# A change to a kernel

A Trainium2 kernel in raw Bass. Each change is traced through the code before it is run; then its result is given, and at the end why.

## The inputs

From the reference program:

~~~python
kernel_name = 'mk_flamingo_gated_d1_seqx_r8_07eef5'
~~~

The reference program's inputs, by name, type and shape:

~~~text
x: float32 [4, 256, 256]
ctx_512: float32 [4, 1601, 64]
g_xattn: float32 [1]
g_ffn: float32 [1]
L0_xattn_Wq: float32 [2048, 256]
L0_xattn_w_kc_q: float32 [16, 128, 192]
L0_xattn_w_kc_kv: float32 [16, 128, 64]
L0_xattn_W_qr: float32 [16, 192, 64]
L0_xattn_W_kr: float32 [16, 64, 64]
L0_xattn_Wo: float32 [256, 2048]
L0_ffn_w1: float32 [1024, 256]
L0_ffn_g1: float32 [256]
L0_ffn_w2: float32 [1024, 256]
L0_ffn_g2: float32 [256]
L0_ffn_w3: float32 [256, 1024]
L0_ffn_g3: float32 [1024]
~~~

## The kernel

This version passes the check below. Parts that the changes do not touch are left out, as marked.

~~~python
from contextlib import ExitStack
import numpy as np
import concourse.bass as bass
from concourse import mybir
F32 = mybir.dt.float32
F32R = mybir.dt.float32r
BF16 = mybir.dt.bfloat16
ALU = mybir.AluOpType
ACT = mybir.ActivationFunctionType
AX = mybir.AxisListType
P = 128
BATCH, SEQ, DIM = 4, 256, 256
TOK = BATCH * SEQ
NT = TOK // P
L, DC = 1601, 64
HEADS, HK, DCQ, R = 16, 128, 192, 64
HP = HEADS // 2
FF = 1024
CH = 124
NC = -(-L // CH)
LAST = L - CH * (NC - 1)
LE = L + 1
GROUPS = (NC + 1) // 2
COLS = 2 * SEQ
MAXW = [402, 400, 400, 400]
MAXO = [0, 402, 802, 1202]
KB = 96
LN_EPS, RMS_EPS = 1e-5, 1e-8
MAGIC = 12582912.0
ATANH_HALF = 0.5493061443340549
MAX_AT = [(k, i) for k in range(6) for i in range(3)][:16]
RING_ITEMS = 18
def rows(c):
    return LAST if c == NC - 1 else CH
def chunks_of(k):
    return [c for c in (2 * k, 2 * k + 1) if c < NC]
def flamingo_block(nc, x, ctx_in, cos_in, sin_in, wq, kcqT, wqr, wkrT, kckv, woT, w1, w2, w3,
                   g1, g2, g3, gx, gf, ident_in, out):
    with ExitStack() as stack:
        def sb(name, shape, dt=F32):
            return stack.enter_context(nc.sbuf_tensor(name, shape, dt))
        def sem(name):
            return stack.enter_context(nc.semaphore(name))
        ps = stack.enter_context(nc.psum_tensor("ps", [P, 8, 512], F32))
# ... lines 45 to 51 left out
        A_all = sb("A_all", [P, HP, 512])
        A_high = sb("A_high", [P, 2, 2, P], F32R)
        A_low = sb("A_low", [P, 2, 2, P], F32R)
# ... lines 55 to 65 left out
        gains12 = sb("gains12", [P, 2, DIM])
        x_sb = A_all[:, HP // 2:, :].rearrange("p a n -> p (a n)").rearrange("p (t d) -> p t d", t=NT)
        stats = sb("stats", [P, NT, 6])
        mv = sb("mv", [P, NT, 2])
        rs = sb("rs", [P, 8, NT])
        gates = sb("gates", [P, 2])
        mul12 = sb("mul12", [P, 2, NT])
        back12 = sb("back12", [P, 2, NT])
        wq_sb = ctxT[:, 0:4, :].rearrange("p a t -> p (a t)").rearrange("p (h c) -> p h c", h=HEADS)
        kcqT_sb = ctxT[0:96, 4:8, :].rearrange("p a t -> p (a t)").rearrange("p (q h k) -> p q h k", q=2, h=HEADS)
        flat = prob[:, :, :].rearrange("p a t -> p (a t)")
        wqr_sb = flat[0:96, 0:2048].rearrange("p (q h r) -> p q h r", q=2, h=HEADS)
        wkrT_sb = flat[0:64, 2048:3072].rearrange("p (h d) -> p h d", h=HEADS)
        flat2 = psumrow[:, :, :].rearrange("p a t -> p (a t)")
        m1T = flat2[0:64, 0:1024].rearrange("p (s h k) -> p s h k", s=2, h=4)
        m2 = flat2[:, 1024:2048].rearrange("p (h e d) -> p h e d", h=8, e=2)
        scratch = sb("scratch", [P, 7168])
        cos_sb = scratch[0:CH, 0:832].rearrange("p (c d) -> p c d", c=NC)
        sin_sb = scratch[0:CH, 832:1664].rearrange("p (c d) -> p c d", c=NC)
        rot = scratch[0:CH, 1664:2496].rearrange("p (c d) -> p c d", c=NC)
        khl = scratch[0:CH, 2560:2560 + 2 * 1664].rearrange("p (s c e d) -> p s c e d", s=2, c=NC, e=2)
        xn = prob[:, 3, :].rearrange("p (t d) -> p t d", d=DIM)
        woT_sb = ctxT[:, 4:8, :].rearrange("p a t -> p (a t)").rearrange("p (h o) -> p h o", h=HEADS)
        kckv_sb = scratch[:, 6144:7168].rearrange("p (h d) -> p h d", h=HEADS)
        B_all = sb("B_all", [P, HP, DIM])
        rot_pool = B_all[0:CH, :, :].rearrange("p a o -> p (a o)")[:, 0:832].rearrange("p (c d) -> p c d", c=NC)
        raw = [scratch[:, o:o + 2048] for o in (0, 2048, 4096)]
        g1_b, g2_b, g3_b = gains12[:, 0, :], gains12[:, 1, :], flat[:, 3072:4096]
        A_flat = A_all[:, :, :].rearrange("p a n -> p (a n)")
        tern = [scratch[:, o:o + 1024].bitcast(BF16) for o in (6144, 0, 1024)]
        q3T = A_flat[:, 2048:3072].bitcast(BF16).rearrange("p (s c k) -> p s c k", s=2, c=8)
        y_sb = scratch[:, 2048:4096].rearrange("p (t d) -> p t d", t=NT)
        ag = A_flat.rearrange("p (t i d) -> p t i d", t=NT, i=2)
        qT12 = scratch[:, 4096:6144].bitcast(BF16).rearrange("p (j k) -> p j k", j=4)
        q12 = flat2[:, 0:2048].bitcast(BF16).rearrange("p (t i d) -> p t i d", t=NT, i=2)
        o_sb = A_flat[:, 3072:3584].rearrange("p (s d) -> p s d", s=2)
# ... lines 102 to 108 left out
        one = sb("one", [P, 96])
# ... lines 110 to 116 left out
        fold_in = sem("fold_in")
# ... lines 118 to 143 left out
        setup_drained = sem("setup_drained")
# ... lines 145 to 186 left out
        SETUP_BANKS = (0, 1, 2, 3, 6, 7)
# ... lines 188 to 200 left out
        def _(sp):
            sp.dma_start(x_sb, x.rearrange("(t p) d -> p t d", p=P)).then_inc(x_in, 16)
            sp.dma_start(ident[:], ident_in).then_inc(ident_loaded, 16)
            sp.dma_start(cos_sb, cos_in).then_inc(tables_in, 16)
            sp.dma_start(sin_sb, sin_in).then_inc(tables_in, 16)
            sp.wait_ge(kv_cleared, 1)
            def load_ctx(b):
                sp.dma_start(kv[:, b, 0:NC - 1, :],
                             ctx_in[b, 0:CH * (NC - 1), :].rearrange("(c p) d -> p c d", p=CH)).then_inc(ctx_loaded[b], 16)
                sp.dma_start(kv[0:LAST, b, NC - 1, :], ctx_in[b, CH * (NC - 1):L, :]).then_inc(ctx_loaded[b], 16)
            load_ctx(0)
            sp.dma_start(kcqT_sb, kcqT).then_inc(fold_in, 16)
            sp.dma_start(wqr_sb, wqr).then_inc(fold_in, 16)
            sp.dma_start(wkrT_sb, wkrT).then_inc(fold_in, 16)
            load_ctx(1)
            sp.dma_start(wq_sb, wq).then_inc(wq_in, 16)
            load_ctx(2)
            load_ctx(3)
            sp.dma_start(kckv_sb, kckv).then_inc(fold_out_in, 16)
            sp.dma_start(gates[:, 0:1], gx.partition_broadcast(P)).then_inc(gates_in, 16)
            sp.dma_start(gates[:, 1:2], gf.partition_broadcast(P)).then_inc(gates_in, 16)
            sp.dma_start(g1_b, g1.partition_broadcast(P)).then_inc(gains_in, 16)
            sp.dma_start(g2_b, g2.partition_broadcast(P)).then_inc(gains_in, 16)
            sp.wait_ge(setup_filled, last_fold1 + 1)
            sp.dma_start(woT_sb, woT).then_inc(fold_out_in, 16)
            sp.wait_ge(setup_filled, item_no[("keys", BATCH - 1, 3)] + 1)
            sp.dma_start(raw[0], w1).then_inc(late_in, 16)
            sp.dma_start(raw[1], w2).then_inc(late_in, 16)
            sp.dma_start(raw[2], w3).then_inc(late_in, 16)
            sp.wait_ge(tern_ready, 2)
            sp.dma_start(y_sb, x.rearrange("(t p) d -> p t d", p=P)).then_inc(x_again, 16)
            sp.wait_ge(den_ready, 4 * HP)
            sp.dma_start(g3_b, g3.partition_broadcast(P)).then_inc(g3_in, 16)
            for t in range(NT):
                sp.wait_ge(y_out, t + 1)
                sp.dma_start(out[t * P:(t + 1) * P, :], o_sb[:, t % 2, :]).then_inc(stored[t % 2], 16)
            for i in range(2):
                sp.wait_ge(stored[i], 16 * NT // 2)
        def project_queries(pe, hp, b, item, staged):
            if staged is not None:
                pe.wait_ge(a_split, staged)
            if not isinstance(item, int) or item > 1:
                pe.wait_ge(ring_drained, item - 1)
            for h in range(2):
                for c in range(2):
                    xh, xl = xhT[:, c, b * SEQ:(b + 1) * SEQ], xlT[:, 2 * b:2 * b + 2, c, :]
                    for i, (a, x_part) in enumerate(((A_high, xh), (A_high, xl), (A_low, xh))):
                        last = nc.tensor.matmul(ps[:, 4, h * SEQ:(h + 1) * SEQ], a[:, c, h, :], x_part,
                                                start=(h == 0 and c == 0 and i == 0),
                                                stop=(c == 1 and i == 2), skip_group_check=True)
            last.then_inc(ring_filled, 1)
        def max_scores(pe, b, n, item):
            t, w = divmod(n, 4)
            j = 1 + n
            if not isinstance(item, int) or item > 1:
                pe.wait_ge(ring_drained, item - 1)
            nc.tensor.matmul(ps[:, 4 + j % 2, 0:MAXW[w]], qA[:, b % 2, t * P:(t + 1) * P],
                             kA[:, b, MAXO[w]:MAXO[w] + MAXW[w]], start=True, stop=True).then_inc(ring_filled, 1)
        def bias_rows(pe, unit, item):
            pe.wait_ge(m_split, unit + 1)
            pe.wait_ge(ring_drained, item - 1)
            for t in range(4):
                last = nc.tensor.matmul(ps[64:67, 5, t * P:(t + 1) * P], mparts[:, t, 0:3], identb[:],
                                        start=(t == 0), stop=True, skip_group_check=True)
            last.then_inc(ring_filled, 1)
        def take_queries(dve, b, unit, item, link):
            dve.wait_ge(ring_filled, item + 1)
            nc.vector.tensor_copy(qA[:, b % 2, :], ps[:, 4, :]).then_inc(q_ready, 1)
            dve.wait_ge(q_ready, unit + 1)
            nc.vector.tensor_tensor(qB[0:DC, b % 2, :], ps[0:DC, 4, :], qA[0:DC, b % 2, :].bitcast(F32),
                                    ALU.subtract).then_inc(ring_drained, 1)
        def take_max(dve, n, item):
            t, w = divmod(n, 4)
            dve.wait_ge(ring_filled, item + 1)
            nc.vector.reduce_max(mx16[:, t, w:w + 1], ps[:, 4 + (1 + n) % 2, 0:MAXW[w]], AX.X).then_inc(ring_drained, 1)
        def split_max(dve, drained, link):
            dve.wait_ge(ring_drained, drained)
            link(nc.vector.tensor_reduce(mx[:], mx16[:], AX.X, ALU.max, negate=True))
            link(nc.vector.tensor_copy(mparts[:, :, 0], mx[:]))
            link(nc.vector.tensor_tensor(mrest[:], mx[:], mparts[:, :, 0], ALU.subtract))
            link(nc.vector.tensor_copy(mparts[:, :, 1], mrest[:]))
            nc.vector.tensor_tensor(mparts[:, :, 2], mrest[:], mparts[:, :, 1], ALU.subtract).then_inc(m_split, 1)
        def take_bias(dve, b, item):
            dve.wait_ge(ring_filled, item + 1)
            nc.vector.tensor_copy(qB[64:67, b % 2, :], ps[64:67, 5, :]).then_inc(ring_drained, 1)
        NORM_AT = [8, 9, 10, 11, 12]
        UNIT_LINKS = 4 + 1
        class Links:
            def __init__(self, eng, s, base=0):
                self.eng, self.s, self.base, self.n = eng, s, base, 0
            def __call__(self, ins):
                self.n += 1
                ins.then_inc(self.s, 1)
                self.eng.wait_ge(self.s, self.base + self.n)
        def rotate(eng, engine, b, rot, link):
            eng.wait_ge(ctx_loaded[b], 32)
            half = DC // 2
            k0 = kv[:, b, :, :]
            link(engine.tensor_tensor(rot[:, :, 0:half], k0[:, :, half:DC], sin_sb[:, :, 0:half], ALU.mult))
            link(engine.tensor_tensor(rot[:, :, half:DC], k0[:, :, 0:half], sin_sb[:, :, half:DC], ALU.mult))
            link(engine.tensor_tensor(k0, k0, cos_sb, ALU.mult))
            return engine.tensor_tensor(k0, k0, rot, ALU.add)
        def keys_b(eng, engine, b):
            eng.wait_ge(setup_drained, item_no[("keys", b, 3)] + 1)
            engine.tensor_copy(kB[0:DC, b, 0:L], kA[0:DC, b, 0:L].bitcast(F32)).then_inc(keysB_ready, 1)
        def row_stats(dve, link, src, n):
            for t in range(NT):
                last = nc.vector.bn_stats(stats[:, t, :], src[:, t, :])
            link(last)
            for t in range(NT):
# ... lines 311 to 321 left out
        UPB = lambda t, i, half: 4 * (t % 2) + 2 * i + half
        W_BANK = 2 * (20 % 2) + 1
        Y_AT = [(0, 2), (1, 2), (2, 2), (4, 2), (5, 2)]
        def weight_sums(pe):
            pe.wait_ge(s_part, 6)
            nc.tensor.matmul(ps[:, W_BANK, 0:6], ones[:], one[:, 48:54], start=True, stop=True).then_inc(s_all, 1)
        def attention_out(pe, t):
            if t % 2 == 0 and t < 6:
                pe.wait_ge(norm_done, 4 * HP - 3 + t // 2)
            if t == 0:
                pe.wait_ge(ring_drained, 18 * (4 * HP - 1) + 17)
            if t == 1:
                pe.wait_ge(ring_drained, 18 * (4 * HP - 1) + 18)
            if t >= 2:
                pe.wait_ge(y_done, t - 1)
# ... lines 337 to 340 left out
        def most_of_output(pe, t):
            pe.wait_ge(y_done, t - 1)
            for hp in range(HP - 1):
                nc.tensor.matmul(ps[:, 4 + t % 2, 0:DIM], ctxT[:, hp, t * P:(t + 1) * P], B_all[:, hp, :],
                                 start=(hp == 0), stop=False)
        def rest_of_output(pe):
            pe.wait_ge(norm_done, 4 * HP)
            for t in (6, 7):
                nc.tensor.matmul(ps[:, 4 + t % 2, 0:DIM], ctxT[:, HP - 1, t * P:(t + 1) * P], B_all[:, HP - 1, :],
                                 start=False, stop=True).then_inc(y_filled, 1)
        def feed_forward_pe(pe):
            def turn_rows(t, bank, half):
                pe.wait_ge(q12_ready, t + 1)
                for i in range(2):
                    for c in range(2):
                        j = 4 * half + 2 * i + c
                        last = nc.tensor.transpose(psb[:, bank, j * P:(j + 1) * P], q12[:, t, i, c * P:(c + 1) * P], identb[:])
                last.then_inc(qT_filled, 1)
# ... lines 359 to 403 left out
        def weight_logarithms(act):
            act.wait_ge(ln_in, 1)
            nc.scalar.activation(one[:, 16:24], one[:, 8:16], ACT.Ln).then_inc(ln_out, 1)
        def roots(act, n):
            act.wait_ge(var_ready, n)
            nc.scalar.activation(rs[:, 1, :], rs[:, 0, :], ACT.Sqrt).then_inc(sqrt_ready, 1)
        def feed_forward_act(act):
            def copy_turned(t, bank):
                act.wait_ge(qT_filled, t + 2)
                nc.scalar.activation(qT12[:, :, t * P:(t + 2) * P].rearrange("p j (h k) -> p h j k", h=2),
                                     psb[:, bank, :].rearrange("p (h j k) -> p h j k", h=2, j=4),
                                     ACT.Copy).then_inc(qT_ready, 2)
            for t in (0, 2):
                copy_turned(t, t // 2)
            roots(act, 3)
            def square(t):
                act.wait_ge(h_done, t + 1)
                if t:
                    act.wait_ge(sq_done, t)
                nc.scalar.activation(junk, h_sb[:, t % 2, :], ACT.Square, accum_out=one[:, 64 + t:65 + t]).then_inc(sq_done, 1)
# ... lines 424 to 439 left out
            for t in range(NT):
                act.wait_ge(q3T_filled, t + 1)
                if t >= 2:
                    act.wait_ge(down_filled, t - 1)
                nc.scalar.activation(q3T[:, t % 2, :, :].rearrange("p c k -> p (c k)"), psb[:, t % 2, :], ACT.Copy).then_inc(q3T_ready, 1)
        def absolute_sum(act, piece):
            if piece == 0:
# ... lines 447 to 463 left out
            def extra(n):
                if n in (0, 1):
                    if n == 0:
                        dve.wait_ge(late_in, 48)
                    cols = slice(n * 1024, (n + 1) * 1024)
                    nc.vector.tensor_scalar(tern[w][:, cols], raw[w][:, cols], one[:, 40 + w:41 + w], None,
                                            ALU.is_lt).then_inc(below_ready, 1)
                if n in (3, 5, 7, 14):
                    q = (3, 5, 7, 14).index(n)
                    dve.wait_ge(below_ready, 2 * w + 1 + q // 2)
                    cols = slice(q * 512, (q + 1) * 512)
                    ins = nc.vector.scalar_tensor_tensor(tern[w][:, cols], raw[w][:, cols], one[:, 36 + w:37 + w],
                                                         tern[w][:, cols], ALU.is_gt, ALU.subtract)
                    if q == 3:
                        ins.then_inc(tern_ready, 1)
            return extra
        def arctanh(dve, link):
            dve.wait_ge(ln_out, 1)
            link(nc.vector.tensor_tensor(one[:, 24:27], one[:, 16:19], one[:, 20:23], ALU.subtract))
            link(nc.vector.tensor_scalar(one[:, 24:27], one[:, 24:27], 0.5, None, ALU.mult))
            nc.vector.tensor_tensor(one[:, 32:35], one[:, 8:11], one[:, 12:15], ALU.mult).then_inc(tanh_in, 1)
        def arctanh_step(dve, link):
            dve.wait_ge(tanh_in, 1)
            link(nc.vector.reciprocal(one[:, 32:35], one[:, 32:35]))
            dve.wait_ge(tanh_out, 1)
            link(nc.vector.tensor_tensor(one[:, 28:31], one[:, 4:7], one[:, 28:31], ALU.subtract))
            link(nc.vector.tensor_tensor(one[:, 28:31], one[:, 28:31], one[:, 32:35], ALU.mult))
            link(nc.vector.tensor_tensor(one[:, 32:35], one[:, 24:27], one[:, 28:31], ALU.add))
        def row_scales(link, root, amax, gain, mul, back):
            link(nc.vector.tensor_tensor(back, root, amax, ALU.mult))
            link(nc.vector.tensor_scalar(back, back, 1e-4, 1.0 / 127.0, ALU.max, ALU.mult))
            link(nc.vector.reciprocal(mul, back))
            nc.vector.tensor_tensor(back, back, gain, ALU.mult)
            link(nc.vector.tensor_tensor(mul, mul, root, ALU.mult))
        def attention_rows(dve, link, lo, hi):
            tiles = range(lo, hi)
            for t in tiles:
# ... lines 501 to 522 left out
            link(last)
        def quantise_rows(dve, link, lo, hi, n):
            link(nc.vector.tensor_scalar(rs[:, 5, :], mv[:, :, 1], LN_EPS, RMS_EPS, ALU.add, ALU.mult))
            link(nc.vector.tensor_tensor(rs[:, 5, :], rs[:, 5, :], mv[:, :, 1], ALU.add))
# ... lines 527 to 536 left out
        def feed_forward_dve(dve, link):
            attention_rows(dve, link, 6, 8)
            quantise_rows(dve, link, 4, 8, 3)
            for t in range(NT):
                dve.wait_ge(up_filled, 2 * t + 2)
                dve.wait_ge(silu_done, t + 1)
                if t >= 2:
                    dve.wait_ge(sq_done, t - 1)
                    dve.wait_ge(hg_done, t - 1)
                nc.vector.scalar_tensor_tensor(h_sb[:, t % 2, :],
                                               ps[:, UPB(t, 1, 0):UPB(t, 1, 0) + 2, :].rearrange("p a n -> p (a n)"),
                                               back12[:, 1, t:t + 1], up[:, t % 2, :], ALU.mult, ALU.mult).then_inc(h_done, 1)
                if t:
                    dve.wait_ge(hg_done, t)
                    nc.vector.tensor_reduce(one[:, 47 + t:48 + t], hg[:, t - 1, :], AX.X, ALU.max, apply_absolute_value=True)
            dve.wait_ge(h_done, NT)
            link(nc.vector.tensor_tensor(hg[:, NT - 1, :], h_sb[:, (NT - 1) % 2, :], g3_b, ALU.mult))
            link(nc.vector.tensor_reduce(one[:, 47 + NT:48 + NT], hg[:, NT - 1, :], AX.X, ALU.max, apply_absolute_value=True))
            dve.wait_ge(sq_done, NT)
            link(nc.vector.tensor_scalar(rs[:, 6, :], one[:, 64:72], 1.0 / FF, None, ALU.mult))
            inverse_root(dve, link, rs[:, 6, :], RMS_EPS, 4)
            row_scales(link, rs[:, 4, :], one[:, 48:56], one[:, 34:35].to_broadcast([P, NT]), rs[:, 6, :], rs[:, 7, :])
            nc.vector.tensor_scalar(rs[:, 7, :], rs[:, 7, :], one[:, 45:46], None, ALU.mult).then_inc(scale3_ready, 1)
            dve.wait_ge(scale3_ready, 1)
            def result(t):
                dve.wait_ge(down_filled, t + 1)
                if t >= 2:
                    dve.wait_ge(stored[t % 2], 16 * (t // 2))
                nc.vector.scalar_tensor_tensor(o_sb[:, t % 2, :], ps[:, 2 + t % 2, 0:DIM], rs[:, 7, t:t + 1],
                                               y_sb[:, t, :], ALU.mult, ALU.add).then_inc(y_out, 1)
            for t in range(NT):
                if t == 0:
                    link(nc.vector.tensor_scalar(hg[:, t, :], hg[:, t, :], rs[:, 6, t:t + 1], MAGIC, ALU.mult, ALU.add))
                else:
                    dve.wait_ge(scaled, t)
                nc.vector.tensor_scalar(q3[t], hg[:, t, :], MAGIC, 127.0, ALU.subtract, ALU.min).then_inc(q3_ready, 1)
                if t >= 2:
                    result(t - 2)
            result(NT - 2)
            result(NT - 1)
        def feed_forward_pool(pool):
            pool.wait_ge(g3_in, 16)
            for t in range(NT - 1):
                pool.wait_ge(h_done, t + 1)
                nc.gpsimd.tensor_tensor(hg[:, t, :], h_sb[:, t % 2, :], g3_b, ALU.mult).then_inc(hg_done, 1)
            pool.wait_ge(scale3_ready, 1)
            for t in range(1, NT):
                nc.gpsimd.tensor_scalar(hg[:, t, :], hg[:, t, :], rs[:, 6, t:t + 1], MAGIC, ALU.mult, ALU.add).then_inc(scaled, 1)
        @block.tensor
        def _(pe):
# ... lines 587 to 600 left out
            def room(n):
                if n >= 6:
                    pe.wait_ge(setup_drained, n - 5)
                    if items[n - 6][0] == "x":
                        pe.wait_ge(x_split, items[n - 6][1] + 1)
            pe.wait_ge(ident_loaded, 16)
            for it in order:
# ... lines 608 to 613 left out
                if it[0] == "x":
                    pe.wait_ge(xn_ready, it[1] // 2 + 1)
                    for j in range(4):
                        t, c = 2 * it[1] + j // 2, j % 2
                        last = nc.tensor.transpose(ps[:, bank, j * P:(j + 1) * P],
                                                   xn[:, t % 4, c * P:(c + 1) * P], ident[:])
                elif it[0] == "keys":
                    _, b, i = it
                    pe.wait_ge(keys_split, b + 1)
                    for j, c in enumerate(range(4 * i, min(4 * i + 4, NC))):
                        last = nc.tensor.transpose(ps[:, bank, j * CH:j * CH + rows(c)],
                                                   khl[0:rows(c), b % 2, c, :, :].rearrange("p e d -> p (e d)"),
                                                   ident[0:rows(c), 0:rows(c)])
                elif it[0] == "fold1":
                    g = it[1]
                    pe.wait_ge(fold_in, 48)
                    for h in range(4):
                        for q in range(2):
                            last = nc.tensor.matmul(ps[0:R, bank, h * P:(h + 1) * P], wqr_sb[:, q, 4 * g + h, :],
                                                    kcqT_sb[:, q, 4 * g + h, :], start=(h == 0 and q == 0), stop=(q == 1),
                                                    skip_group_check=True)
                elif it[0] == "fold2":
                    g = it[1]
                    pe.wait_ge(setup_drained, item_no[("fold1", g)] + 1)
                    for h in range(4):
                        last = nc.tensor.matmul(ps[:, bank, h * DC:(h + 1) * DC], m1T[:, g % 2, h, :],
                                                wkrT_sb[:, 4 * g + h, :], start=(h == 0), stop=True, skip_group_check=True)
                elif it[0] == "fold_out":
                    pe.wait_ge(fold_out_in, 32)
                    for j in range(2):
                        for h in range(2):
                            head = 2 * (2 * it[1] + j) + h
                            last = nc.tensor.matmul(ps[64 * h:64 * h + 64, bank, j * DIM:(j + 1) * DIM],
                                                    kckv_sb[:, head, :], woT_sb[:, head, :],
                                                    start=(j == 0), stop=True, skip_group_check=True)
                else:
                    _, g, c = it
                    pe.wait_ge(setup_drained, item_no[("fold2", g)] + 1)
                    pe.wait_ge(wq_in, 16)
                    for h in range(4):
                        last = nc.tensor.matmul(ps[:, bank, h * P:(h + 1) * P], wq_sb[:, 4 * g + h, c * P:(c + 1) * P],
                                                m2[:, 4 * (g % 2) + h, :, :].rearrange("p e d -> p (e d)"),
                                                start=(h == 0), stop=True, skip_group_check=True)
                last.then_inc(setup_filled, 1)
            pe.wait_ge(setup_drained, len(items))
            pe.wait_ge(const_set, 3)
            pe.wait_ge(ones_set, 1)
            def weighted_sum(hp, b, k):
                u, G = 4 * hp + b, 28 * hp + 7 * b + k
                pe.wait_ge(exp_done, G + 1)
                if k == 0 and not (isinstance(hp, int) and hp == 0 and b < 2):
                    pe.wait_ge(norm_done, u - 1)
                for c in chunks_of(k):
                    for h in range(2):
                        last = nc.tensor.matmul(ps[64 * h:64 * h + 64, 6 + b % 2, 0:SEQ], kv[0:rows(c), b, c, :],
                                                prob[0:rows(c), (7 * b + k) % 4, (c % 2) * COLS + h * SEQ:(c % 2) * COLS + (h + 1) * SEQ],
                                                start=(c == 0), stop=(c == NC - 1))
                    if c == chunks_of(k)[-1]:
                        last.then_inc(pv_done, 1)
            def denominators(hp, b):
                u = 4 * hp + b
                pe.wait_ge(den_summed, u + 1)
                for h in range(2):
                    last = nc.tensor.matmul(ps[64 * h:64 * h + 64, 6 + b % 2, SEQ:2 * SEQ], ones[0:CH, 0:DC],
                                            psumrow[0:CH, b % 2, h * SEQ:(h + 1) * SEQ], start=True, stop=True)
                last.then_inc(den_ready, 1)
            def unit(hp, b, has_prev=True, has_next=True, has_after=True, extra=None):
                u = 4 * hp + b
                prev = (hp, b - 1) if b else (hp - 1, 3)
                nb = (b + 1) % 4
                item = 72 * hp + 18 * (b + 1)
                for k in range(GROUPS):
                    def slot(i, k=k):
                        if has_prev and (k, i) == (2, 2):
                            denominators(*prev)
                        if has_next and (k, i) in MAX_AT:
                            n = MAX_AT.index((k, i))
                            if n == 0:
                                pe.wait_ge(q_ready, u + 2)
                            max_scores(pe, nb, n, item + 1 + n)
                        if has_next and (k, i) == (6, 1):
                            bias_rows(pe, u + 1, item + 17)
                        if has_after and (k, i) == (6, 1):
                            project_queries(pe, hp, (b + 2) % 4, item + 18, hp + 2 if b == 2 else None)
                        if extra:
                            extra(k, i)
                    G = 28 * hp + 7 * b + k
                    if not (isinstance(hp, int) and G < 2):
                        pe.wait_ge(exp_done, G - 1)
                    for c in chunks_of(k):
                        o = ps[0:rows(c), 2 * ((7 * b + k) % 2) + c % 2, :]
                        nc.tensor.matmul(o, kA[:, b, c * CH:c * CH + rows(c)], qA[:, b % 2, :], start=True, stop=False)
                    slot(0)
                    if k == 0:
                        pe.wait_ge(ring_drained, 72 * hp + 18 * b + 18)
                        if isinstance(hp, int) and hp == 0:
                            pe.wait_ge(keysB_ready, b + 1)
                    for c in chunks_of(k):
                        o = ps[0:rows(c), 2 * ((7 * b + k) % 2) + c % 2, :]
                        last = nc.tensor.matmul(o, kB[:, b, c * CH:c * CH + rows(c)], qB[:, b % 2, :], start=False, stop=True)
                    last.then_inc(scores_ready, 1)
                    slot(1)
# ... lines 716 to 720 left out
            def sum_slots(b):
                def extra(k, i):
                    if (b, k, i) == (2, 6, 2):
                        weight_sums(pe)
                    if (b, k, i) == (3, 0, 2):
                        pe.wait_ge(s_copied, 1)
                return extra
            def output_slots(k, i):
                if (k, i) in Y_AT:
                    attention_out(pe, 1 + Y_AT.index((k, i)))
            def first_output(k, i):
                if (k, i) == (6, 2):
                    attention_out(pe, 0)
            for b in range(4):
                unit(0, b, has_prev=b > 0, extra=sum_slots(b))
            with pe.Fori(1, HP - 1) as hp:
                for b in range(4):
                    unit(hp, b)
            for b in range(4):
                unit(HP - 1, b, has_next=b < 3, has_after=b < 2,
                     extra={2: first_output, 3: output_slots}.get(b))
            weighted_sum(HP - 1, 3, GROUPS - 1)
            most_of_output(pe, 6)
            denominators(HP - 1, 3)
            feed_forward_pe(pe)
        @block.scalar
        def _(act):
            def stage(hp):
                nc.scalar.activation(A_high[:].rearrange("p c h n -> p (c h n)"), A_all[:, hp, :] if isinstance(hp, int)
                                     else A_all[:, bass.ds(hp, 1), :].rearrange("p a n -> p (a n)"),
                                     ACT.Copy).then_inc(a_staged, 1)
            roots(act, 1)
            link = Links(act, act_chain)
            for n, it in enumerate(items):
                act.wait_ge(setup_filled, n + 1)
                bank = SETUP_BANKS[n % 6]
                if it[0] == "x":
                    last = nc.scalar.activation(
                        xhT[:, :, 2 * it[1] * P:(2 * it[1] + 2) * P].rearrange("p c (t k) -> p t c k", t=2),
                        ps[:, bank, :].rearrange("p (t c k) -> p t c k", t=2, c=2), ACT.Copy)
                elif it[0] == "keys":
                    _, b, i = it
                    w = sum(rows(c) for c in range(4 * i, min(4 * i + 4, NC)))
                    last = nc.scalar.activation(kA[:, b, 4 * i * CH:4 * i * CH + w], ps[:, bank, 0:w], ACT.Copy)
                    if i == 0:
                        link(last)
                        last = nc.scalar.activation(kA[:, b, L:LE], ps[:, bank, 0:1], ACT.Copy)
                elif it[0] == "fold1":
                    last = nc.scalar.activation(m1T[:, it[1] % 2, :, :], ps[0:R, bank, :].rearrange("p (h k) -> p h k", h=4),
                                                ACT.Copy)
                elif it[0] == "fold2":
                    g = it[1]
                    src = ps[:, bank, 0:4 * DC].rearrange("p (h d) -> p h d", h=4)
                    link(nc.scalar.activation(m2[:, 4 * (g % 2):4 * (g % 2) + 4, 0, :], src, ACT.Copy))
                    last = nc.scalar.activation(m2[:, 4 * (g % 2):4 * (g % 2) + 4, 1, :], src, ACT.Copy)
                elif it[0] == "fold_out":
                    if it[1] == 0:
                        act.wait_ge(rotated, 2)
                    last = nc.scalar.activation(B_all[:, 2 * it[1]:2 * it[1] + 2, :],
                                                ps[:, bank, :].rearrange("p (a o) -> p a o", a=2), ACT.Copy)
                else:
                    _, g, c = it
                    last = nc.scalar.activation(
                        A_all[:, 2 * g:2 * g + 2, c * 256:(c + 1) * 256],
                        ps[:, bank, :].rearrange("p (a n) -> p a n", a=2), ACT.Copy)
                last.then_inc(setup_drained, 1)
                if it == ("fold3", 0, 1):
                    act.wait_ge(setup_drained, n + 1)
                    stage(0)
            act.wait_ge(gates_in, 32)
            nc.scalar.activation(one[:, 44:46], gates[:], ACT.Tanh).then_inc(gate_tanh, 1)
            def unit(hp, b, has_next):
                for k in range(GROUPS):
                    G = 28 * hp + 7 * b + k
                    act.wait_ge(scores_ready, G + 1)
                    if not (isinstance(hp, int) and G < 4):
                        act.wait_ge(pv_done, G - 3)
                        j = 7 * b + k - 4
# ... lines 799 to 825 left out
        def _(dve):
# ... lines 827 to 833 left out
            row_stats(dve, link, x_sb, 1)
            def normalised(half):
                if half:
                    dve.wait_ge(setup_filled, item_no[("x", 1)] + 1)
                for t in range(4 * half, 4 * half + 4):
                    last = nc.vector.tensor_scalar(xn[:, t % 4, :], x_sb[:, t, :], mv[:, t, 0:1], rs[:, 4, t:t + 1],
                                                   ALU.subtract, ALU.mult)
                last.then_inc(xn_ready, 1)
            def split_keys(b):
# ... lines 843 to 845 left out
                if b >= 2:
                    dve.wait_ge(setup_filled, item_no[("keys", b - 2, 3)] + 1)
                link(nc.vector.tensor_copy(khl[:, b % 2, :, 0, :].bitcast(F32R), k0))
                nc.vector.tensor_tensor(khl[:, b % 2, :, 1, :].bitcast(F32R), k0, khl[:, b % 2, :, 0, :],
                                        ALU.subtract).then_inc(keys_split, 1)
            def split_x(i):
                n = item_no[("x", i)]
                dve.wait_ge(setup_drained, n + 1)
                nc.vector.tensor_tensor(xlT[:, 2 * i:2 * i + 2, :, :],
                                        ps[:, SETUP_BANKS[n % 6], :].rearrange("p (t c k) -> p t c k", t=2, c=2),
                                        xhT[:, :, 2 * i * P:(2 * i + 2) * P].bitcast(F32).rearrange("p c (t k) -> p t c k", t=2),
                                        ALU.subtract).then_inc(x_split, 1)
            def split_A(pair):
                dve.wait_ge(a_staged, pair + 1)
                whole = (A_all[:, pair, :] if isinstance(pair, int)
                         else A_all[:, bass.ds(pair, 1), :].rearrange("p a n -> p (a n)"))
                nc.vector.tensor_tensor(A_low[:].rearrange("p c h n -> p (c h n)"), whole,
                                        A_high[:].bitcast(F32).rearrange("p c h n -> p (c h n)"),
                                        ALU.subtract).then_inc(a_split, 1)
            normalised(0)
            dve.wait_ge(tables_in, 32)
            link(rotate(dve, nc.vector, 0, rot, link))
            split_x(0)
            split_x(1)
            split_keys(0)
            normalised(1)
            split_x(2)
            split_x(3)
            split_keys(1)
            split_A(0)
            link(rotate(dve, nc.vector, 2, rot, link))
            take_queries(dve, 0, 0, 0, link)
            for n in range(16):
# ... lines 879 to 883 left out
            take_queries(dve, 1, 1, 18, link)
            def unit(hp, b, link, has_prev=True, has_next=True, has_after=True, extra=None, has_next_pair=True):
                u = 4 * hp + b
                prev = (hp, b - 1) if b else (hp - 1, 3)
# ... lines 888 to 902 left out
            def normalise(dve, hp, b, link, piece):
# ... lines 904 to 912 left out
                else:
                    dst = (ctxT[:, hp, b * SEQ:(b + 1) * SEQ] if isinstance(hp, int)
                           else ctxT[:, bass.ds(hp, 1), b * SEQ:(b + 1) * SEQ].rearrange("p a n -> p (a n)"))
                    nc.vector.tensor_tensor(dst, ps[:, 6 + b % 2, 0:SEQ], recip[:], ALU.mult).then_inc(norm_done, 1)
            unit(0, 0, link, has_prev=False)
            unit(0, 1, link)
# ... lines 919 to 930 left out
            arctanh(dve, link)
            unit(HP - 1, 2, link, has_after=False, has_next_pair=False)
            arctanh_step(dve, link)
            attention_rows(dve, link, 0, 2)
            for piece in range(5):
                normalise(dve, HP - 1, 2, link, piece)
            attention_rows(dve, link, 2, 4)
            quantise_rows(dve, link, 0, 4, 2)
            attention_rows(dve, link, 4, 6)
            for piece in range(5):
                normalise(dve, HP - 1, 3, link, piece)
            feed_forward_dve(dve, link)
        @block.gpsimd
        def _(pool):
            nc.gpsimd.memset(kv[:, :, NC - 1, :], 0.0).then_inc(kv_cleared, 1)
            pool.wait_ge(kv_cleared, 1)
            nc.gpsimd.memset(kB[64:KB, :, :].bitcast(F32), 1.0).then_inc(ones_set, 1)
            pool.wait_ge(ones_set, 1)
            pool.wait_ge(tables_in, 32)
            for b in (1, 3):
                rotate(pool, nc.gpsimd, b, rot_pool, Links(pool, pool_chain, 3 * (b // 2))).then_inc(rotated, 1)
                pool.wait_ge(rotated, b // 2 + 1)
            for b in range(BATCH):
                keys_b(pool, nc.gpsimd, b)
            def unit(hp, b):
                u = 4 * hp + b
                acc = psumrow[0:CH, b % 2, :]
                first = isinstance(hp, int) and hp == 0
                for k in range(1, GROUPS):
                    G = 28 * hp + 7 * b + k
                    n, w = (CH, 2 * COLS) if k < GROUPS - 1 else (LAST, COLS)
                    pool.wait_ge(exp_done, G + 1)
                    cur = prob[0:n, (7 * b + k) % 4, 0:w]
                    if k == 1:
                        if not (first and b < 2):
                            pool.wait_ge(den_ready, u - 1)
                        prv = prob[0:n, (7 * b) % 4, 0:w]
                    else:
                        pool.wait_ge(p_summed, 24 * hp + 6 * b + k - 1)
                        prv = acc[0:n, 0:w]
                    nc.gpsimd.tensor_tensor(acc[0:n, 0:w], prv, cur, ALU.add).then_inc(p_summed, 1)
                pool.wait_ge(p_summed, 24 * hp + 6 * b + 6)
                nc.gpsimd.tensor_tensor(acc[:, 0:COLS], acc[:, 0:COLS], acc[:, COLS:2 * COLS], ALU.add).then_inc(den_summed, 1)
            for b in range(4):
                unit(0, b)
            with pool.Fori(1, HP) as hp:
                for b in range(4):
                    unit(hp, b)
            feed_forward_pool(pool)
def _rope_tables(length, dim):
    inv = np.float32(1.0) / np.power(np.float32(10000.0), np.arange(0, dim, 2, dtype=np.float32) / np.float32(dim))
    freqs = np.arange(length, dtype=np.float32)[:, None] * inv[None, :]
    sin, cos = np.repeat(np.sin(freqs), 2, -1), np.repeat(np.cos(freqs), 2, -1)
    sin[:, :dim // 2] = -sin[:, :dim // 2]
    out = []
    for t in (cos, sin):
        t = np.concatenate([t, np.zeros((NC * CH - length, dim), np.float32)])
        out.append(np.ascontiguousarray(t.reshape(NC, CH, dim).transpose(1, 0, 2)))
    return out
def kernel(**inputs):
    import concourse.bacc as bacc
    from concourse.bass_utils import run_bass_kernel_spmd
    a = {k: np.asarray(v) for k, v in inputs.items()}
    cos, sin = _rope_tables(L, DC)
    lay = {
        "x": a["x"].reshape(TOK, DIM),
        "ctx": a["ctx_512"],
        "cos": cos,
        "sin": sin,
        "wq": a["L0_xattn_Wq"].reshape(HEADS, HK, DIM).transpose(1, 0, 2),
        "kcqT": a["L0_xattn_w_kc_q"].reshape(HEADS, HK, 2, 96).transpose(3, 2, 0, 1),
        "wqr": a["L0_xattn_W_qr"].reshape(HEADS, 2, 96, R).transpose(2, 1, 0, 3),
        "wkrT": a["L0_xattn_W_kr"].transpose(2, 0, 1),
        "kckv": a["L0_xattn_w_kc_kv"].transpose(1, 0, 2),
        "woT": a["L0_xattn_Wo"].reshape(DIM, HEADS, HK).transpose(2, 1, 0),
        "w1": a["L0_ffn_w1"].reshape(FF, 2, P).transpose(2, 1, 0).reshape(P, 2 * FF),
        "w2": a["L0_ffn_w2"].reshape(FF, 2, P).transpose(2, 1, 0).reshape(P, 2 * FF),
        "w3": a["L0_ffn_w3"].reshape(DIM, 8, P).transpose(2, 1, 0).reshape(P, 8 * DIM),
        "g1": a["L0_ffn_g1"],
        "g2": a["L0_ffn_g2"],
        "g3": a["L0_ffn_g3"],
        "gx": a["g_xattn"],
        "gf": a["g_ffn"],
        "ident": np.eye(P, dtype=np.float32),
    }
    nc = bacc.Bacc("TRN2", target_bir_lowering=False, num_devices=1)
    arrays, args = {}, []
    for name, v in lay.items():
        arrays[f"in_{name}"] = np.ascontiguousarray(v)
        args.append(nc.dram_tensor(f"in_{name}", v.shape, F32, kind="ExternalInput").ap())
    args.append(nc.dram_tensor("out_0", (TOK, DIM), F32, kind="ExternalOutput").ap())
    flamingo_block(nc, *args)
    r = run_bass_kernel_spmd(nc, [arrays], core_ids=[0])
    return r.results[0]["out_0"].reshape(BATCH, SEQ, DIM)
~~~

## The check

Each version is built for the chip and then run in the instruction-level simulator with its race detector on. The run must end, and the outputs must be finite and agree with the reference within bounds. A version can fail by a data race, a semaphore race, a deadlock, NaN or inf, wrong values, a read of memory that it has not written, or a refusal by the build. The simulator fills memory that was never written with NaN and refuses most reads of bytes that still belong to an earlier tile.

## Change 1, to the kernel above

~~~diff
--- before.py
+++ after.py
@@ -75,13 +75,13 @@
         kcqT_sb = ctxT[0:96, 4:8, :].rearrange("p a t -> p (a t)").rearrange("p (q h k) -> p q h k", q=2, h=HEADS)
         flat = prob[:, :, :].rearrange("p a t -> p (a t)")
         wqr_sb = flat[0:96, 0:2048].rearrange("p (q h r) -> p q h r", q=2, h=HEADS)
-        wkrT_sb = flat[0:64, 2048:3072].rearrange("p (h d) -> p h d", h=HEADS)
+        wkrT_sb = flat[:, 2048:3072].rearrange("p (a h d) -> p a h d", a=HP, h=2)
         flat2 = psumrow[:, :, :].rearrange("p a t -> p (a t)")
-        m1T = flat2[0:64, 0:1024].rearrange("p (s h k) -> p s h k", s=2, h=4)
-        m2 = flat2[:, 1024:2048].rearrange("p (h e d) -> p h e d", h=8, e=2)
+        m1T = flat2[:, 0:512].rearrange("p (s h k) -> p s h k", s=2, h=2)
+        m2 = flat2[:, 1024:1536].rearrange("p (h d) -> p h d", h=8)
         scratch = sb("scratch", [P, 7168])
-        cos_sb = scratch[0:CH, 0:832].rearrange("p (c d) -> p c d", c=NC)
-        sin_sb = scratch[0:CH, 832:1664].rearrange("p (c d) -> p c d", c=NC)
+        cos_sb = scratch[0:CH, 0:416].rearrange("p (c d) -> p c d", c=NC)
+        sin_sb = scratch[0:CH, 832:1248].rearrange("p (c d) -> p c d", c=NC)
         rot = scratch[0:CH, 1664:2496].rearrange("p (c d) -> p c d", c=NC)
         khl = scratch[0:CH, 2560:2560 + 2 * 1664].rearrange("p (s c e d) -> p s c e d", s=2, c=NC, e=2)
         xn = prob[:, 3, :].rearrange("p (t d) -> p t d", d=DIM)
@@ -211,7 +211,8 @@
             load_ctx(0)
             sp.dma_start(kcqT_sb, kcqT).then_inc(fold_in, 16)
             sp.dma_start(wqr_sb, wqr).then_inc(fold_in, 16)
-            sp.dma_start(wkrT_sb, wkrT).then_inc(fold_in, 16)
+            for h in range(2):
+                sp.dma_start(wkrT_sb[R * h:R * h + R, :, h, :], wkrT[h]).then_inc(fold_in, 16)
             load_ctx(1)
             sp.dma_start(wq_sb, wq).then_inc(wq_in, 16)
             load_ctx(2)
@@ -245,7 +246,7 @@
                 for c in range(2):
                     xh, xl = xhT[:, c, b * SEQ:(b + 1) * SEQ], xlT[:, 2 * b:2 * b + 2, c, :]
                     for i, (a, x_part) in enumerate(((A_high, xh), (A_high, xl), (A_low, xh))):
-                        last = nc.tensor.matmul(ps[:, 4, h * SEQ:(h + 1) * SEQ], a[:, c, h, :], x_part,
+                        last = nc.tensor.matmul(ps[:, 4, h * SEQ:(h + 1) * SEQ], a[:, h, c, :], x_part,
                                                 start=(h == 0 and c == 0 and i == 0),
                                                 stop=(c == 1 and i == 2), skip_group_check=True)
             last.then_inc(ring_filled, 1)
@@ -296,9 +297,17 @@
             eng.wait_ge(ctx_loaded[b], 32)
             half = DC // 2
             k0 = kv[:, b, :, :]
-            link(engine.tensor_tensor(rot[:, :, 0:half], k0[:, :, half:DC], sin_sb[:, :, 0:half], ALU.mult))
-            link(engine.tensor_tensor(rot[:, :, half:DC], k0[:, :, 0:half], sin_sb[:, :, half:DC], ALU.mult))
-            link(engine.tensor_tensor(k0, k0, cos_sb, ALU.mult))
+            def pairs(a):
+                return a.rearrange("p c (f e) -> p (c f) e", e=2)
+            def twice(table, lo, hi):
+                return table[:, :, lo // 2:hi // 2].unsqueeze(3).to_broadcast([CH, NC, (hi - lo) // 2, 2])
+            for lo in (0, half):
+                other = half - lo
+                link(engine.tensor_tensor(rot[:, :, lo:lo + half].rearrange("p c (f e) -> p c f e", e=2),
+                                          k0[:, :, other:other + half].rearrange("p c (f e) -> p c f e", e=2),
+                                          twice(sin_sb, lo, lo + half), ALU.mult))
+            link(engine.tensor_tensor(pairs(k0), pairs(k0), cos_sb.rearrange("p c f -> p (c f)").unsqueeze(2)
+                                      .to_broadcast([CH, NC * half, 2]), ALU.mult))
             return engine.tensor_tensor(k0, k0, rot, ALU.add)
         def keys_b(eng, engine, b):
             eng.wait_ge(setup_drained, item_no[("keys", b, 3)] + 1)
@@ -626,18 +635,21 @@
                                                    ident[0:rows(c), 0:rows(c)])
                 elif it[0] == "fold1":
                     g = it[1]
-                    pe.wait_ge(fold_in, 48)
-                    for h in range(4):
+                    pe.wait_ge(fold_in, 64)
+                    for j in range(2):
                         for q in range(2):
-                            last = nc.tensor.matmul(ps[0:R, bank, h * P:(h + 1) * P], wqr_sb[:, q, 4 * g + h, :],
-                                                    kcqT_sb[:, q, 4 * g + h, :], start=(h == 0 and q == 0), stop=(q == 1),
-                                                    skip_group_check=True)
+                            for h in range(2):
+                                head = 4 * g + 2 * j + h
+                                last = nc.tensor.matmul(ps[64 * h:64 * h + R, bank, j * P:(j + 1) * P], wqr_sb[:, q, head, :],
+                                                        kcqT_sb[:, q, head, :], start=(j == 0 and q == 0), stop=(q == 1),
+                                                        skip_group_check=True)
                 elif it[0] == "fold2":
                     g = it[1]
                     pe.wait_ge(setup_drained, item_no[("fold1", g)] + 1)
-                    for h in range(4):
-                        last = nc.tensor.matmul(ps[:, bank, h * DC:(h + 1) * DC], m1T[:, g % 2, h, :],
-                                                wkrT_sb[:, 4 * g + h, :], start=(h == 0), stop=True, skip_group_check=True)
+                    for j in range(2):
+                        last = nc.tensor.matmul(ps[:, bank, j * 2 * DC:(j + 1) * 2 * DC], m1T[:, g % 2, j, :],
+                                                wkrT_sb[:, 2 * g + j, :, :].rearrange("p h d -> p (h d)"),
+                                                start=(j == 0), stop=True, skip_group_check=True)
                 elif it[0] == "fold_out":
                     pe.wait_ge(fold_out_in, 32)
                     for j in range(2):
@@ -651,9 +663,8 @@
                     pe.wait_ge(setup_drained, item_no[("fold2", g)] + 1)
                     pe.wait_ge(wq_in, 16)
                     for h in range(4):
-                        last = nc.tensor.matmul(ps[:, bank, h * P:(h + 1) * P], wq_sb[:, 4 * g + h, c * P:(c + 1) * P],
-                                                m2[:, 4 * (g % 2) + h, :, :].rearrange("p e d -> p (e d)"),
-                                                start=(h == 0), stop=True, skip_group_check=True)
+                        last = nc.tensor.matmul(ps[:, bank, h * DC:(h + 1) * DC], wq_sb[:, 4 * g + h, c * P:(c + 1) * P],
+                                                m2[:, 4 * (g % 2) + h, :], start=(h == 0), stop=True, skip_group_check=True)
                 last.then_inc(setup_filled, 1)
             pe.wait_ge(setup_drained, len(items))
             pe.wait_ge(const_set, 3)
@@ -684,8 +695,6 @@
                 item = 72 * hp + 18 * (b + 1)
                 for k in range(GROUPS):
                     def slot(i, k=k):
-                        if has_prev and (k, i) == (2, 2):
-                            denominators(*prev)
                         if has_next and (k, i) in MAX_AT:
                             n = MAX_AT.index((k, i))
                             if n == 0:
@@ -695,6 +704,8 @@
                             bias_rows(pe, u + 1, item + 17)
                         if has_after and (k, i) == (6, 1):
                             project_queries(pe, hp, (b + 2) % 4, item + 18, hp + 2 if b == 2 else None)
+                        if has_prev and (k, i) == (2, 2):
+                            denominators(*prev)
                         if extra:
                             extra(k, i)
                     G = 28 * hp + 7 * b + k
@@ -746,7 +757,7 @@
         @block.scalar
         def _(act):
             def stage(hp):
-                nc.scalar.activation(A_high[:].rearrange("p c h n -> p (c h n)"), A_all[:, hp, :] if isinstance(hp, int)
+                nc.scalar.activation(A_high[:].rearrange("p h c n -> p (h c n)"), A_all[:, hp, :] if isinstance(hp, int)
                                      else A_all[:, bass.ds(hp, 1), :].rearrange("p a n -> p (a n)"),
                                      ACT.Copy).then_inc(a_staged, 1)
             roots(act, 1)
@@ -766,13 +777,12 @@
                         link(last)
                         last = nc.scalar.activation(kA[:, b, L:LE], ps[:, bank, 0:1], ACT.Copy)
                 elif it[0] == "fold1":
-                    last = nc.scalar.activation(m1T[:, it[1] % 2, :, :], ps[0:R, bank, :].rearrange("p (h k) -> p h k", h=4),
-                                                ACT.Copy)
+                    last = nc.scalar.activation(m1T[:, it[1] % 2, :, :],
+                                                ps[:, bank, 0:2 * P].rearrange("p (h k) -> p h k", h=2), ACT.Copy)
                 elif it[0] == "fold2":
                     g = it[1]
-                    src = ps[:, bank, 0:4 * DC].rearrange("p (h d) -> p h d", h=4)
-                    link(nc.scalar.activation(m2[:, 4 * (g % 2):4 * (g % 2) + 4, 0, :], src, ACT.Copy))
-                    last = nc.scalar.activation(m2[:, 4 * (g % 2):4 * (g % 2) + 4, 1, :], src, ACT.Copy)
+                    last = nc.scalar.activation(m2[:, 4 * (g % 2):4 * (g % 2) + 4, :],
+                                                ps[:, bank, 0:4 * DC].rearrange("p (h d) -> p h d", h=4), ACT.Copy)
                 elif it[0] == "fold_out":
                     if it[1] == 0:
                         act.wait_ge(rotated, 2)
@@ -781,8 +791,9 @@
                 else:
                     _, g, c = it
                     last = nc.scalar.activation(
-                        A_all[:, 2 * g:2 * g + 2, c * 256:(c + 1) * 256],
-                        ps[:, bank, :].rearrange("p (a n) -> p a n", a=2), ACT.Copy)
+                        A_all[:, 2 * g:2 * g + 2, :].rearrange("p a (h c e d) -> p (a h) c e d", h=2, c=2, e=2)[:, :, c, :, :],
+                        ps[:, bank, 0:4 * DC].rearrange("p (h d) -> p h d", h=4).unsqueeze(2).to_broadcast([P, 4, 2, DC]),
+                        ACT.Copy)
                 last.then_inc(setup_drained, 1)
                 if it == ("fold3", 0, 1):
                     act.wait_ge(setup_drained, n + 1)
@@ -859,8 +870,8 @@
                 dve.wait_ge(a_staged, pair + 1)
                 whole = (A_all[:, pair, :] if isinstance(pair, int)
                          else A_all[:, bass.ds(pair, 1), :].rearrange("p a n -> p (a n)"))
-                nc.vector.tensor_tensor(A_low[:].rearrange("p c h n -> p (c h n)"), whole,
-                                        A_high[:].bitcast(F32).rearrange("p c h n -> p (c h n)"),
+                nc.vector.tensor_tensor(A_low[:].rearrange("p h c n -> p (h c n)"), whole,
+                                        A_high[:].bitcast(F32).rearrange("p h c n -> p (h c n)"),
                                         ALU.subtract).then_inc(a_split, 1)
             normalised(0)
             dve.wait_ge(tables_in, 32)
@@ -942,6 +953,7 @@
             feed_forward_dve(dve, link)
         @block.gpsimd
         def _(pool):
+            nc.gpsimd.memset(flat[:, 2048:3072], 0.0)
             nc.gpsimd.memset(kv[:, :, NC - 1, :], 0.0).then_inc(kv_cleared, 1)
             pool.wait_ge(kv_cleared, 1)
             nc.gpsimd.memset(kB[64:KB, :, :].bitcast(F32), 1.0).then_inc(ones_set, 1)
@@ -984,8 +996,8 @@
     sin[:, :dim // 2] = -sin[:, :dim // 2]
     out = []
     for t in (cos, sin):
-        t = np.concatenate([t, np.zeros((NC * CH - length, dim), np.float32)])
-        out.append(np.ascontiguousarray(t.reshape(NC, CH, dim).transpose(1, 0, 2)))
+        t = np.concatenate([t[:, ::2], np.zeros((NC * CH - length, dim // 2), np.float32)])
+        out.append(np.ascontiguousarray(t.reshape(NC, CH, dim // 2).transpose(1, 0, 2)))
     return out
 def kernel(**inputs):
     import concourse.bacc as bacc
@@ -1000,7 +1012,7 @@
         "wq": a["L0_xattn_Wq"].reshape(HEADS, HK, DIM).transpose(1, 0, 2),
         "kcqT": a["L0_xattn_w_kc_q"].reshape(HEADS, HK, 2, 96).transpose(3, 2, 0, 1),
         "wqr": a["L0_xattn_W_qr"].reshape(HEADS, 2, 96, R).transpose(2, 1, 0, 3),
-        "wkrT": a["L0_xattn_W_kr"].transpose(2, 0, 1),
+        "wkrT": a["L0_xattn_W_kr"].reshape(HP, 2, DC, R).transpose(1, 3, 0, 2),
         "kckv": a["L0_xattn_w_kc_kv"].transpose(1, 0, 2),
         "woT": a["L0_xattn_Wo"].reshape(DIM, HEADS, HK).transpose(2, 1, 0),
         "w1": a["L0_ffn_w1"].reshape(FF, 2, P).transpose(2, 1, 0).reshape(P, 2 * FF),
~~~

### Trace

1. Hunks in order.
 - Views: `wkrT_sb` is now all 128 partitions of `flat[2048:3072]` as (a=8, h=2, d=64); `m1T` is `flat2[:, 0:512]`, `m2` is `flat2[:, 1024:1536]`; `cos_sb` and `sin_sb` are 416 columns each.
 - SP: two DMAs for `wkrT_sb`, each +16 on `fold_in`.
 - `project_queries`: `a[:, h, c, :]`.
 - `rotate`: half-width tables, broadcast by pairs.
 - PE setup: fold1, fold2 and fold3 matmuls; wait 64.
 - PE `unit`: `denominators(*prev)` moves behind the ring work of slot (2,2).
 - ACT: `stage` order, fold1, fold2 and fold3 drains; one `link` removed.
 - DVE: `split_A` order.
 - Pool: new memset of `flat[:, 2048:3072]`.
 - Host: tables `[:, ::2]`, `wkrT` layout.

2. Off-diagonal zeros. `wkrT_sb[R * h:R * h + R, :, h, :]` fills partitions 0-63 at h=0 and 64-127 at h=1. The other half of each row is written only by the new memset, which has no increment. Could the DMAs overtake it? SP runs `sp.wait_ge(kv_cleared, 1)` before every load of `load_ctx(0)` and after. `kv_cleared` is raised by the next Pool memset. The Trainium skill's GPSIMD page says each core finishes its share of one instruction before starting the next, and that an instruction completes when all eight cores are done with writes landed. Its warning concerns a core reading another core's partitions, which the kv memset does not do. So the increment stands behind the first memset on every core, and the DMA follows it.

3. DMA shapes and counts. The host gives (8,2,64,64) transposed (1,3,0,2), that is [h, r, a, d]; `wkrT[h]` is [64, 8, 64], equal to the destination. `fold_in` receives kcqT 16, wqr 16 and 2 × 16, in all 64, and `pe.wait_ge(fold_in, 64)` needs all of them. No partial total can meet it.

4. Are the widened bytes used by someone else at that time? Slot 2 of `prob` is columns 2048-3071; wqr lies in slots 0-1 and `xn` in slot 3. The first exponentials into slot 2 come after `scores_ready`, which PE raises behind all setup matmuls. `m1T` on partitions 64-127 lies in `psumrow`, first reused by Pool after `exp_done`, later still. Aliases on left-out lines cannot be checked.

5. fold1, g=0. Order j, q, h. (0,0,0) has start on partitions 0-63, columns 0-127; (0,0,1) has start on 64-127. Does the second clear the first's bits? A zero region is the bank times the quadrants written, so these are quadrants 0-1 and 2-3, disjoint. q=1 then adds. j=1, q=0 has no start: columns 128-255 still have bits clear, so it overwrites, then q=1 adds. Last trip g=3 uses heads 12-15. K=96, M=64, column tiles 0 and 64 are legal. The drain reads `ps[:, bank, 0:2 * P]`, 128 × 256, all written; `m1T[:, s]` is [128, 2, 128], equal.

6. fold2, g=1, j=0: lhsT `m1T[:, 1, 0, :]` holds heads 4 and 5 on the two partition halves; rhs `wkrT_sb[:, 2]` holds heads 4 and 5 block-diagonally. The result [128, (h d)] at columns 0-127 is head 4 then head 5; j=1 gives heads 6, 7. The zero blocks of step 2 cancel the cross terms. Drain: 256 columns as four heads into `m2[:, 4:8, :]`; heads in place.

7. fold3: `m2[:, 4 * (g % 2) + h, :]` gives [128, 64] in columns 64h, 256 in all. The drain target `A_all[:, 2g:2g+2, :]` splits 512 as h2·c2·e2·d64; a step 512 equals 2 × h step 256, so (a h) merges to four entries. Taking c leaves [128, 4, 2, 64]; the source broadcasts [128, 4, 1, 64] over e. Both copies of the 64 values match the former m2 e-pair. Readers: `stage` copies flat into `A_high` (h c n), `split_A` the same, and `project_queries` indexes `[:, h, c, :]`. `stage(0)` waits for ("fold3", 0, 1), when both c are drained. The order agrees everywhere printed. Over x_sb, which is `A_all[:, 4:8]`, the same items g=2,3 write at the same places in the order.

8. Removed link. `Links` counts its own increments, so the keys links after the first simply get smaller numbers. The m2 copy is now one instruction raising `setup_drained`. Does other code count `act_chain` absolutely? The printed lines show none; lines 799-825 and `absolute_sum` are left out.

9. rotate. Tables 13 × 32 = 416 columns; `[:, ::2]` keeps one of each equal pair, and the sign flip at d<32 becomes f<16. lo=0: rot 0-31 from k0 32-63 times `sin[0:16]` doubled; lo=32: rot 32-63 from k0 0-31 times `sin[16:32]`. This equals the former pair of products. Operands have three free dims (13, 16, 2), the number `split_x` already gives to a VectorE `tensor_tensor` and what the three 3-D patterns of that instruction allow. The cos product has 416 × 2. Links per call: 2 + 1 = 3, as `Links(pool, pool_chain, 3 * (b // 2))` requires: base 0, then 3. In-place `k0` is equal in shape on both sides.

10. Moved `denominators`. In slot (2,2) `max_scores` has n=8 and waits `ring_drained` ≥ item+8, that is take_max n=6 drained. Could DVE be stuck in normalise, waiting for `den_ready`, before n=6? `NORM_AT` begins at 8, so the printed list puts it later; the DVE unit body is left out. `max_scores(8)` can therefore go, then PE waits `den_summed`, which Pool raises from `exp_done` of the preceding unit. No cycle. Banks: 5 against 6 or 7. For the last unit `has_next` is false, so `denominators` alone runs there.

11. Space does not grow. The memset's F32 view matches what the DMA and `xn` put in the same tensor; GpSimd writes SBUF only.

12. Weighing: no printed line gives a fault. The riskiest new access is the unsignalled memset beneath the two wkrT loads; it closes through the following memset's `then_inc(kv_cleared, 1)` with `sp.wait_ge(kv_cleared, 1)`. Left over are unseen users of `act_chain` and the unseen DVE unit. The forecast is that the version passes.

Verdict before the run: it passes the check (chance of passing: 83 in 100).

### Result

The version passed the check.

## Why change 1 passed

A near version failed with a data race:

~~~text
PsumBankConflict: PSUM bank conflict (core 0): PE WRITE(ps) and the earlier PE WRITE(ps) both use PSUM bank 2, partitions 0-31, and nothing orders them: the earlier instruction is PE instruction #38 and engine PE is only synchronized with PE instructions through #16. PSUM collision: two Tensor Engine matmuls from different row tiles (stationary operands at SBUF partitions 0 and 64, tiling mode 64x128) write the same PSUM bank quadrant (partitions 0-127 and 0-127) without ordering. The PE array runs different row tiles of one tiling mode concurrently; on trn2 this is NRT error 1004 (PSUM_COLLISION) at 4 or more fp32 columns per matmul and silently wrong sums at 1-2 columns.
[cut]
~~~

From that version to this one (the hunks that bear on the fault; one other is left out):

~~~diff
--- before.py
+++ after.py
@@ -76,5 +76,5 @@
         flat = prob[:, :, :].rearrange("p a t -> p (a t)")
         wqr_sb = flat[0:96, 0:2048].rearrange("p (q h r) -> p q h r", q=2, h=HEADS)
-        wkrT_sb = flat[:, 2048:2560].rearrange("p (h d) -> p h d", h=HP)
+        wkrT_sb = flat[:, 2048:3072].rearrange("p (a h d) -> p a h d", a=HP, h=2)
         flat2 = psumrow[:, :, :].rearrange("p a t -> p (a t)")
         m1T = flat2[:, 0:512].rearrange("p (s h k) -> p s h k", s=2, h=2)
@@ -212,5 +212,6 @@
             sp.dma_start(kcqT_sb, kcqT).then_inc(fold_in, 16)
             sp.dma_start(wqr_sb, wqr).then_inc(fold_in, 16)
-            sp.dma_start(wkrT_sb, wkrT).then_inc(fold_in, 16)
+            for h in range(2):
+                sp.dma_start(wkrT_sb[R * h:R * h + R, :, h, :], wkrT[h]).then_inc(fold_in, 16)
             load_ctx(1)
             sp.dma_start(wq_sb, wq).then_inc(wq_in, 16)
@@ -635,5 +636,5 @@
                 elif it[0] == "fold1":
                     g = it[1]
-                    pe.wait_ge(fold_in, 48)
+                    pe.wait_ge(fold_in, 64)
                     for j in range(2):
                         for q in range(2):
@@ -646,9 +647,8 @@
                     g = it[1]
                     pe.wait_ge(setup_drained, item_no[("fold1", g)] + 1)
-                    for h in range(4):
-                        half = slice(R * (h % 2), R * (h % 2) + R)
-                        last = nc.tensor.matmul(ps[:, bank, h * DC:(h + 1) * DC], m1T[half, g % 2, h // 2, :],
-                                                wkrT_sb[half, 2 * g + h // 2, :], start=(h == 0), stop=True,
-                                                skip_group_check=True)
+                    for j in range(2):
+                        last = nc.tensor.matmul(ps[:, bank, j * 2 * DC:(j + 1) * 2 * DC], m1T[:, g % 2, j, :],
+                                                wkrT_sb[:, 2 * g + j, :, :].rearrange("p h d -> p (h d)"),
+                                                start=(j == 0), stop=True, skip_group_check=True)
                 elif it[0] == "fold_out":
                     pe.wait_ge(fold_out_in, 32)
@@ -954,4 +954,5 @@
         @block.gpsimd
         def _(pool):
+            nc.gpsimd.memset(flat[:, 2048:3072], 0.0)
             nc.gpsimd.memset(kv[:, :, NC - 1, :], 0.0).then_inc(kv_cleared, 1)
             pool.wait_ge(kv_cleared, 1)
~~~

The place most easily broken is fold2, where two heads share `m1T` on partition halves. The near version multiplied each half separately: `m1T[half, g % 2, h // 2, :]`, with `R * (h % 2)` starting at partition 0 or 64. Those are two row tiles of mode 64x128. Both wrote all 128 partitions of one bank, and `skip_group_check=True` orders nothing. The message reports this for bank 2, operands at 0 and 64; among the printed matmuls only the near version's fold2 takes 64-partition stationary operands starting at 0 and 64, so the pair is fold2's. Disjoint columns do not help.

The rule is in the message and in the Trainium skill's PSUM page: different row tiles of one tiling mode must not write one bank × quadrant at once, and order in the TensorE queue does not prevent it.

The passing version contracts all 128 partitions: `m1T[:, g % 2, j, :]` against `wkrT_sb[:, 2 * g + j, :, :]`. Both matmuls use one row tile. The heads stay separate because `wkrT_sb` is block-diagonal. `nc.gpsimd.memset(flat[:, 2048:3072], 0.0)` writes the zeros, and the two loads of `wkrT[h]` follow `sp.wait_ge(kv_cleared, 1)`. `pe.wait_ge(fold_in, 64)` covers both loads. A run without the memset: not run.

In fold1 both halves start at stationary partition 0 and differ only in column tile, which the skill allows in one bank.

On a chip. No chip run of this version is shown, and a pass in the simulator leaves that open.

The trace in hindsight. The forecast was right. Steps 2 and 6 decided it: the zeros precede the loads, and the full-height product keeps the heads apart. The row-tile rule was never tested for fold2; step 6 treated it as arithmetic only, and step 5 looked only at column tiles.

Step 10 is false in "`denominators` alone runs there": for the last unit, b = 3, `output_slots` also runs, and (2, 2) is in `Y_AT` at index 2, so `attention_out(pe, 3)` follows it.

Steps 4, 8, 10 and 11 leaned on lines left out: other aliases, `act_chain` users, the DVE unit and the dtype of `prob`. The pass shows no fault there in simulation.

To carry over. When a change packs two K=64 operands onto partition halves 0-63 and 64-127, check whether their matmuls write one PSUM bank and quadrant. If they are merged into one K=128 product instead, check that the off-diagonal zeros are written before the product reads them, and before the loads where, as here, one memset also covers the bytes that the loads fill.
